# A change to a kernel

A Trainium2 kernel in Tile for eight cores. Each change is traced through the code before it is run; then its result is given, and at the end why.

## The inputs

From the reference program:

~~~python
kernel_name = 'mk_prb_d1_jaxref_r4_0041d0'
~~~

The reference program's inputs, by name, type and shape, before any split over the cores:

~~~text
L0_attn_x: bfloat16 [4, 2048, 256]
L0_attn_w_q: bfloat16 [256, 256]
L0_attn_w_k: bfloat16 [256, 256]
L0_attn_w_v: bfloat16 [256, 256]
L0_attn_w_o: bfloat16 [256, 256]
L0_ffn_weight: bfloat16 [256, 256]
L0_ffn_bias: bfloat16 [256]
L0_ffn_delta_w: bfloat16 [256, 8]
L0_ffn_delta_act: bfloat16 [1]
~~~

## The kernel

This version passes the check below.

~~~python
import math
import concourse.bass as bass
import concourse.tile as tile
from concourse import mybir
F32 = mybir.dt.float32
BF16 = mybir.dt.bfloat16
I16 = mybir.dt.int16
I32 = mybir.dt.int32
ALU = mybir.AluOpType
ACTF = mybir.ActivationFunctionType
AX = mybir.AxisListType
N_CORES = 8
HEADS, HD, D = 16, 16, 256
OWN = 1024
NKT = 16
NHG = 4
LN2 = math.log(2.0)
QSCALE = 0.25 * 128.0 / LN2
EXP_SCALE = LN2 / 128.0
MARGIN = 70.0
SHIFTS = (0, 43, 85)
Y_BIAS = 16045.7606
A_CYCLE = (3, 2)
def plan_groups():
    groups = []
    for b in range(8):
        items = [(kt, h) for kt in range(16) for h in range(4)]
        on_dve = [0] * 4
        for i in range(18):
            n = A_CYCLE[i % 2] + (2 if i == 17 else 1)
            chunk, items = items[:n], items[n:]
            dve = []
            while len(dve) < n - A_CYCLE[i % 2]:
                dve.append(min((it for it in chunk if it not in dve), key=lambda it: on_dve[it[1]]))
                on_dve[dve[-1][1]] += 1
            groups.append([b, [it for it in chunk if it not in dve], dve, i == 17])
        assert not items
    return groups
def input_shard_spec():
    return {"L0_attn_x": (("core_a", "core_b"), None, None)}
def kernel(tc, ins, outs):
    nc = tc.nc
    out = outs[0]
    xf = ins["L0_attn_x"][:, :, :].flatten_outer_dims()
    pid = nc.sync.partition_id()
    cst = tc.alloc_tile_pool(name="cst", bufs=1)
    wrk = tc.alloc_tile_pool(name="wrk", bufs=3)
    pp = tc.alloc_tile_pool(name="pp", bufs=8)
    pd = tc.alloc_tile_pool(name="pd", bufs=5)
    pools = [pd, pp, wrk, cst]
    ps = {"early": tc.alloc_tile_pool(name="ps_early", bufs=8, space=bass.MemoryType.PSUM)}
    def misc_ps(shape, dtype=F32):
        if "early" in ps:
            return ps["early"].tile(shape, dtype, tag="m", name="misc")
        return ps["d"].tile(shape, dtype, tag="d", name="misc")
    x_sb = cst.tile([128, 16, D], BF16, name="x_sb")
    own0 = nc.sync.snap((pid % 2) * OWN)
    oth0 = nc.sync.snap(OWN - (pid % 2) * OWN)
    for g in range(4):
        base = own0 if g < 2 else oth0
        rows = xf[bass.ds(base + (g % 2) * 512, 512), :]
        nc.sync.dma_start(
            out=x_sb[:, g * 4 : g * 4 + 4, :],
            in_=rows.rearrange("(t p) d -> p t d", p=128),
        )
    wraw = {}
    for nm in ("w_k", "w_q", "w_v", "w_o"):
        t = cst.tile([128, 2, D], BF16, name=nm)
        nc.scalar.dma_start(out=t[:], in_=ins["L0_attn_" + nm][:, :].rearrange("(c p) i -> p c i", p=128))
        wraw[nm] = t
    nc.scalar.preload_act_table_set("natural_log_exp_and_others")
    wf_raw = cst.tile([128, 2, D], BF16, name="wf_raw")
    nc.sync.dma_start(out=wf_raw[:], in_=ins["L0_ffn_weight"][:, :].rearrange("(c p) i -> p c i", p=128))
    dwa = cst.tile([128, 17], BF16, name="dwa")
    nc.sync.dma_start(out=dwa[:, 0:16].rearrange("p (c b) -> p c b", c=2),
                      in_=ins["L0_ffn_delta_w"][:, :].rearrange("(c p) i -> p c i", p=128))
    nc.sync.dma_start(out=dwa[:, 16:17],
                      in_=ins["L0_ffn_delta_act"][:].rearrange("(a i) -> a i", a=1).to_broadcast([128, 1]))
    bias_sb = cst.tile([1, D], BF16, name="bias_sb")
    nc.sync.dma_start(out=bias_sb[:], in_=ins["L0_ffn_bias"][:].rearrange("(a i) -> a i", a=1))
    ones_f = cst.tile([128, 128], F32, name="ones_f")
    nc.vector.memset(ones_f[:], 1.0)
    id_f = cst.tile([128, 128], F32, name="id_f")
    ident = cst.tile([128, 128], BF16, name="ident")
    for dst in (ident, id_f):
        nc.gpsimd.affine_select(out=dst[:], in_=ones_f[:], compare_op=ALU.is_equal, fill=0.0, base=0,
                                pattern=[[-1, 128]], channel_multiplier=1)
    eps_t = cst.tile([128, 1], F32, name="eps_t")
    nc.vector.memset(eps_t[:], 1e-5)
    tiny_t = cst.tile([128, 1], F32, name="tiny_t")
    nc.vector.memset(tiny_t[:], 1e-18)
    wqt = cst.tile([128, 2, HEADS, 32], BF16, name="wqt")
    wkt = cst.tile([128, 2, HEADS, 32], BF16, name="wkt")
    e_k = cst.tile([128, 1], F32, name="e_k")
    ones512 = cst.tile([1, 128], BF16, name="ones512")
    v_sb = cst.tile([128, NKT, HEADS, 32], BF16, name="v_sb")
    cpl = cst.tile([128, 8, HEADS, 32], BF16, name="cpl")
    nc.vector.memset(cpl[:], 0.0)
    nc.gpsimd.memset(wkt[:], 0.0)
    nc.gpsimd.memset(wqt[:], 0.0)
    nc.gpsimd.memset(ones512[:], 1.0)
    zeros = cst.tile([128, 32], BF16, name="zeros")
    nc.gpsimd.memset(zeros[:], 0.0)
    nc.gpsimd.memset(v_sb[:, :, :, 16:32], 1.0)
    mv = cst.tile([128, 16, 2], F32, name="mv")
    rstd = cst.tile([128, 16], F32, name="rstd")
    nbias = cst.tile([128, 16], F32, name="nbias")
    xt = cst.tile([128, 2, 2048], BF16, name="xt")
    def bn(g):
        sts = []
        for t in range(4 * g, 4 * g + 4):
            sts.append(wrk.tile([128, 6], F32, tag="bn", name="st", bufs=8))
            nc.vector.bn_stats(sts[-1][:], x_sb[:, t, :])
        for t in range(4):
            nc.vector.bn_aggr(mv[:, 4 * g + t, :], sts[t][:])
    xns = {}
    def normalize(g):
        sl = slice(4 * g, 4 * g + 4)
        lnv = wrk.tile([128, 4], F32, tag="lnv", name="lnv")
        nc.scalar.activation(lnv[:], mv[:, sl, 1], ACTF.Ln, bias=eps_t[:])
        nc.scalar.activation(rstd[:, sl], lnv[:], ACTF.Exp, scale=-0.5)
        nc.vector.scalar_tensor_tensor(nbias[:, sl], mv[:, sl, 0], -1.0, rstd[:, sl], op0=ALU.mult, op1=ALU.mult)
        xns[g] = wrk.tile([128, 4, D], BF16, tag="xn", name="xn_bf", bufs=2)
        for t in range(4 * g, 4 * g + 4):
            eng = nc.vector if t % 4 < 3 else nc.gpsimd
            eng.tensor_scalar(xns[g][:, t - 4 * g, :], x_sb[:, t, :], rstd[:, t : t + 1], nbias[:, t : t + 1],
                              op0=ALU.mult, op1=ALU.add)
    def transpose_x(g):
        tp = misc_ps([128, 2, 512], BF16)
        for i in range(4):
            for fc in range(2):
                nc.tensor.transpose(tp[:, fc, i * 128 : (i + 1) * 128],
                                    xns[g][:, i, fc * 128 : (fc + 1) * 128], ident[:])
        nc.scalar.copy(xt[:, :, g * 512 : (g + 1) * 512], tp[:])
    def transpose_w(src):
        tp = misc_ps([128, 2, D], BF16)
        for fc in range(2):
            for c in range(2):
                nc.tensor.transpose(tp[:, fc, c * 128 : (c + 1) * 128], src[:, c, fc * 128 : (fc + 1) * 128], ident[:])
        return tp
    def simple_t(nm):
        t = cst.tile([128, 2, D], BF16, name=nm + "t")
        nc.scalar.copy(t[:], transpose_w(wraw[nm])[:])
        return t
    def pad_heads(dst, src):
        for fc in range(2):
            nc.gpsimd.tensor_copy(dst[:, fc, :, 0:16], src[:, fc, :].rearrange("p (h d) -> p h d", h=HEADS))
    k2 = cst.tile([128, 16, HEADS], F32, name="k2")
    q2 = cst.tile([128, 8, HEADS], F32, name="q2")
    def norms2(wt, t2, dst):
        ps = misc_ps([128, 2, D])
        for i in range(2):
            t = 2 * t2 + i
            for fc in range(2):
                nc.tensor.matmul(ps[:, i, :], lhsT=xt[:, fc, t * 128 : (t + 1) * 128], rhs=wt[:, fc, :],
                                 start=fc == 0, stop=fc == 1)
        sq = wrk.tile([128, 2, D], F32, tag="sq", name="sq", bufs=4)
        nc.scalar.activation(sq[:], ps[:], ACTF.Square)
        return lambda: nc.vector.tensor_reduce(dst, sq[:].rearrange("p t (h d) -> p t h d", h=HEADS), axis=AX.X,
                                               op=ALU.add)
    def norms_k(t2):
        return norms2(wkf, t2, k2[:, 2 * t2 : 2 * t2 + 2, :])
    def norms_q(t2):
        return norms2(wqf, t2, q2[:, 2 * t2 : 2 * t2 + 2, :])
    lnk = cst.tile([128, HEADS], F32, name="lnk")
    lnq = cst.tile([128, 8, HEADS], F32, name="lnq")
    def shifts():
        kmx = cst.tile([128, HEADS], F32, name="kmx")
        nc.vector.tensor_reduce(kmx[:], k2[:].rearrange("p t h -> p h t"), axis=AX.X, op=ALU.max)
        tp = misc_ps([16, 128])
        yield
        nc.tensor.transpose(tp[:], kmx[:], id_f[:])
        km1 = cst.tile([16, 1], F32, name="km1")
        nc.vector.tensor_reduce(km1[:], tp[:], axis=AX.X, op=ALU.max)
        kd = cst.tile([16, 16], F32, name="kd")
        nc.vector.tensor_scalar_mul(kd[:], id_f[0:16, 0:16], km1[:])
        kb = misc_ps([128, 16])
        nc.tensor.matmul(kb[:], lhsT=ones_f[0:16, :], rhs=kd[:], start=True, stop=True)
        yield
        nc.scalar.activation(lnk[:], kb[:], ACTF.Ln, bias=tiny_t[:])
        nc.vector.tensor_add(lnq[:], lnq[:], lnk[:].unsqueeze(1).to_broadcast([128, 8, HEADS]))
        nc.scalar.activation(lnq[:], lnq[:], ACTF.Exp, scale=0.5)
        nc.vector.tensor_scalar(cpl[:, :, :, 16], lnq[:], -1.0, 4.0 * MARGIN, op0=ALU.mult, op1=ALU.add)
    qts = [cst.tile([128, OWN], BF16, name=f"qt{h}") for h in range(NHG)]
    kts = [cst.tile([128, 2 * OWN], BF16, name=f"kt{h}") for h in range(NHG)]
    def four(w, i, hg):
        return w[:, i, 4 * hg : 4 * hg + 4, :].rearrange("p h d -> p (h d)")
    def proj_k(hg, m, eng):
        pt = misc_ps([128, 512])
        sl = slice(m * 512, (m + 1) * 512)
        for fc in range(2):
            nc.tensor.matmul(pt[:], lhsT=four(wkt, fc, hg), rhs=xt[:, fc, sl], start=fc == 0, stop=fc == 1)
        if eng == "act":
            nc.scalar.activation(kts[hg][:, sl], pt[:], ACTF.Identity, bias=e_k[:])
        else:
            nc.vector.tensor_scalar_add(kts[hg][:, sl], pt[:], e_k[:])
    def proj_q(hg, qb, eng):
        pt = misc_ps([128, 512])
        sl = slice(qb * 512, (qb + 1) * 512)
        nc.tensor.matmul(pt[:], lhsT=four(wqt, 0, hg), rhs=xt[:, 0, sl], start=True, stop=False)
        for t in range(4):
            nc.tensor.matmul(pt[:, t * 128 : (t + 1) * 128], lhsT=four(cpl, qb * 4 + t, hg), rhs=ident[:],
                             start=False, stop=False)
        nc.tensor.matmul(pt[:], lhsT=four(wqt, 1, hg), rhs=xt[:, 1, sl], start=False, stop=True)
        if eng == "act":
            nc.scalar.mul(qts[hg][:, sl], pt[:], QSCALE)
        else:
            nc.vector.tensor_scalar_mul(qts[hg][:, sl], pt[:], QSCALE)
    def proj_v(k2, eng):
        pt = misc_ps([128, 2, D])
        for i in range(2):
            kt = 2 * k2 + i
            for fc in range(2):
                nc.tensor.matmul(pt[:, i, :], lhsT=xt[:, fc, kt * 128 : (kt + 1) * 128], rhs=wvt[:, fc, :],
                                 start=fc == 0, stop=fc == 1)
        src = pt[:].rearrange("p k (h d) -> p (k h) d", h=HEADS)
        dst = v_sb[:, 2 * k2 : 2 * k2 + 2, :, 0:16].rearrange("p k h d -> p (k h) d")
        if eng == "act":
            nc.scalar.copy(dst, src)
        else:
            nc.vector.tensor_copy(dst, src)
    groups = plan_groups()
    d_items = sorted({it for g in groups for it in g[2]})
    v_x = cst.tile([128, len(d_items), 2, NHG, 32], BF16, name="v_x")
    def scaled_v(n):
        kt, h = d_items[n]
        for z in range(2):
            nc.gpsimd.tensor_scalar(v_x[:, n, z, :, :], v_sb[:, kt, h:HEADS:4, :],
                                    2.0 ** (-SHIFTS[z + 1] / 128.0), 0.0, op0=ALU.mult, op1=ALU.add)
    every = cst.tile([128, N_CORES, 4, D], BF16, name="every")
    scaled = every[:].rearrange("p r c d -> p (r c d)").bitcast(F32)
    wft = cst.tile([128, 2, D], BF16, name="wft")
    xq_t = cst.tile([128, 2, OWN], BF16, name="xq_t")
    fac = cst.tile([128, 17], F32, name="fac")
    amax = cst.tile([128, 5, 16], F32, name="amax")
    sc = cst.tile([128, 5, 16], F32, name="sc")
    inv = cst.tile([128, 5, 16], F32, name="inv")
    n_u = 2 * D
    def factors():
        a = cst.tile([128, 17], F32, name="fac_t")
        nc.vector.tensor_scalar(a[:], dwa[:], 8.0, -8.0, op0=ALU.min, op1=ALU.max)
        nc.scalar.activation(a[:], a[:], ACTF.Exp, scale=8.0)
        yield
        nc.vector.tensor_scalar_add(a[:], a[:], 1.0)
        nc.vector.reciprocal(a[:], a[:])
        nc.vector.tensor_scalar(a[:], a[:], -LN2, 0.5 * LN2, op0=ALU.mult, op1=ALU.add)
        nc.scalar.activation(fac[:], a[:], ACTF.Exp)
        yield
    def unit(u):
        return scaled[:, u * n_u : (u + 1) * n_u]
    def blocks3(ap):
        return ap.rearrange("p (b k) -> p b k", k=32)
    wf3 = wf_raw[:].rearrange("p c (b k) -> p (c b) k", k=32)
    def ffn_scales():
        nc.vector.tensor_reduce(amax[:, 4, :], wf3, axis=AX.X, op=ALU.max, apply_absolute_value=True)
        for u in range(4):
            for i in range(2):
                t = 2 * u + i
                nc.gpsimd.tensor_scalar(unit(u)[:, i * D : (i + 1) * D], x_sb[:, t, :], rstd[:, t : t + 1],
                                        nbias[:, t : t + 1], op0=ALU.mult, op1=ALU.add)
            yield
            yield
            nc.vector.tensor_reduce(amax[:, u, :], blocks3(unit(u)), axis=AX.X, op=ALU.max, apply_absolute_value=True)
            yield
        nc.vector.tensor_scalar_max(amax[:], amax[:], 1e-30)
        yield
        nc.vector.tensor_single_scalar(amax[:].bitcast(I32), amax[:].bitcast(I32), 0x7F800000, op=ALU.bitwise_and)
        yield
        nc.vector.tensor_scalar_mul(sc[:], amax[:], 0.25)
        yield
        nc.vector.tensor_mul(sc[:, 4, :], sc[:, 4, :], fac[:, 0:16])
        yield
        nc.vector.reciprocal(inv[:], sc[:])
        yield
        nc.vector.tensor_scalar(inv[:, 0:4, :], inv[:, 0:4, :], ifac[:], 0.0, op0=ALU.mult, op1=ALU.add)
        yield
        nc.vector.tensor_scalar_mul(sc[:, 4, :], sc[:, 4, :], fac[:, 16:17])
        yield
    def ffn_unit(u):
        xs = unit(u)
        nc.gpsimd.tensor_mul(blocks3(xs), wf3 if u == 4 else blocks3(xs),
                             inv[:, u, :].unsqueeze(2).to_broadcast([128, 16, 32]))
        yield
        yield
        nc.vector.tensor_scalar(xs, xs, 6.0, -6.0, op0=ALU.min, op1=ALU.max)
        yield
        mg = wrk.tile([128, n_u], I32, tag="mg", name="mg", bufs=2)
        nc.vector.tensor_single_scalar(mg[:], xs.bitcast(I32), 0x7F800000, op=ALU.bitwise_and)
        yield
        nc.vector.tensor_scalar(mg[:].bitcast(F32), mg[:].bitcast(F32), 1.0, 1.5 * 2.0**22, op0=ALU.max, op1=ALU.mult)
        nc.gpsimd.tensor_add(xs, xs, mg[:].bitcast(F32))
        yield
        nc.gpsimd.tensor_sub(xs, xs, mg[:].bitcast(F32))
        yield
        xq = wrk.tile([128, 2, D], BF16, tag="xq", name="xq", bufs=2)
        nc.gpsimd.tensor_mul(blocks3(xq[:].rearrange("p c d -> p (c d)")), blocks3(xs),
                             sc[:, u, :].unsqueeze(2).to_broadcast([128, 16, 32]))
        yield
        yield
        yield
        yield True
        dst = wft[:] if u == 4 else xq_t[:, :, u * n_u // 2 : (u + 1) * n_u // 2]
        nc.vector.tensor_copy(dst, transpose_w(xq)[:])
        yield
    E = mybir.EngineType
    region = tc.manual_schedule(engines={E.PE, E.Activation, E.DVE})
    region.__enter__()
    bn(0)
    fa = factors()
    next(fa)
    wkf = simple_t("w_k")
    wqf = simple_t("w_q")
    pad_heads(wkt, wkf)
    pad_heads(wqt, wqf)
    normalize(0)
    bn(1)
    wvt = simple_t("w_v")
    transpose_x(0)
    normalize(1)
    next(fa)
    ifac = cst.tile([128, 1], F32, name="ifac")
    nc.vector.reciprocal(ifac[:], fac[:, 16:17])
    reds = [norms_k(0), norms_q(0), norms_k(1), norms_q(1)]
    bn(2)
    transpose_x(1)
    for f in reds:
        f()
    normalize(2)
    reds = [norms_k(2), norms_q(2), norms_k(3), norms_q(3)]
    bn(3)
    transpose_x(2)
    proj_v(0, "act")
    proj_v(1, "act")
    for f in reds:
        f()
    normalize(3)
    reds = [norms_k(4), norms_k(5)]
    proj_v(2, "act")
    proj_v(3, "act")
    transpose_x(3)
    for f in reds:
        f()
    nc.scalar.activation(lnq[:], q2[:], ACTF.Ln, bias=tiny_t[:])
    nc.vector.tensor_reduce(e_k[:], id_f[:, 16:128:32], axis=AX.X, op=ALU.add)
    for f in [norms_k(6), norms_k(7)]:
        f()
    sh = shifts()
    next(sh)
    wot = simple_t("w_o")
    for m in range(4):
        proj_k(0, m, "act")
    next(sh)
    proj_v(4, "dve")
    for m in range(2):
        proj_k(1, m, "act")
    for _ in sh:
        pass
    proj_q(0, 0, "dve")
    proj_v(5, "act")
    proj_v(6, "dve")
    proj_v(7, "act")
    for m in range(2, 4):
        proj_k(1, m, "act")
    proj_q(1, 0, "dve")
    for h in (2, 3):
        for m in range(4):
            proj_k(h, m, "act" if m % 2 else "dve")
        proj_q(h, 0, "act" if h == 2 else "dve")
    warm = misc_ps([128, 512])
    for _ in range(4):
        nc.tensor.matmul(warm[:], lhsT=ident[:], rhs=xt[:, 0, 0:512], start=True, stop=True)
    for n in range(len(d_items)):
        scaled_v(n)
    ps.pop("early").release()
    ps["a"] = tc.alloc_tile_pool(name="ps_a", bufs=1, space=bass.MemoryType.PSUM)
    ps["d"] = tc.alloc_tile_pool(name="ps_d", bufs=2, space=bass.MemoryType.PSUM)
    ps["o"] = tc.alloc_tile_pool(name="ps_o", bufs=1, space=bass.MemoryType.PSUM)
    pools[:0] = [ps["o"], ps["d"], ps["a"]]
    recips = cst.tile([128, 8, 4, 4], F32, name="recips")
    lsum = cst.tile([128, 8, 4, 4], F32, name="lsum")
    attn = [cst.tile([128, 4, D], BF16, name=f"attn{qb}") for qb in range(2)]
    a_ps, d_ps = {}, {}
    o_tiles = {}
    pv_queue = []
    pv_state = {"blk": 0, "done": 0}
    d_state = {"y": None, "items": []}
    def qk(ps_ap, b, kt, h):
        qb, hg = b // NHG, b % NHG
        r = slice(32 * h, 32 * h + 32)
        nc.tensor.matmul(ps_ap, lhsT=kts[hg][r, kt * 128 : (kt + 1) * 128],
                         rhs=qts[hg][r, qb * 512 : (qb + 1) * 512], start=True, stop=True)
    def emit_qk(g, again=0):
        b, ah, dh, _ = groups[g]
        t = ps["a"].tile([128, A_CYCLE[g % 2], 512], F32, tag=f"a{g % 2}", name="s_a")
        a_ps[g] = t
        for _ in range(1 + again):
            for i, (kt, h) in enumerate(ah):
                qk(t[:, i, :], b, kt, h)
        d_ps[g] = []
        for kt, h in dh:
            d_ps[g].append(ps["d"].tile([128, 512], F32, tag="d", name="s_d"))
            qk(d_ps[g][-1][:], b, kt, h)
    def flush_d(g, b):
        y, its = d_state["y"], d_state["items"]
        if not its:
            return
        hg, n = b % NHG, len(its)
        nc.vector.tensor_single_scalar(y[1][:, 0:n, :], y[0][:, 0:n, :], SHIFTS[1], op=ALU.add)
        nc.gpsimd.tensor_scalar(y[2][:, 0:n, :], y[0][:, 0:n, :], 1.0, float(SHIFTS[2]), op0=ALU.mult, op1=ALU.add)
        for z, lag in enumerate((1, 2, 5)):
            for k, (kt, h) in enumerate(its):
                v = v_sb[:, kt, 4 * hg + h, :] if z == 0 else v_x[:, d_items.index((kt, h)), z - 1, hg, :]
                pv_queue.append((g + lag, b, h, v, y[z][:, k, :].bitcast(BF16)))
        d_state["items"] = []
    def emit_d(g):
        b, _, dh, last = groups[g]
        for it, t in zip(dh, d_ps.pop(g)):
            if not d_state["items"]:
                d_state["y"] = [pd.tile([128, 2, 512], I16, tag=f"y{z}", name=f"y{z}") for z in range(3)]
            n = len(d_state["items"])
            d_state["items"].append(it)
            nc.vector.tensor_scalar(d_state["y"][0][:, n, :], t[:], Y_BIAS, 0.0, op0=ALU.add, op1=ALU.max)
            if len(d_state["items"]) == 2:
                flush_d(g, b)
        if last:
            flush_d(g, b)
    def emit_exp(g):
        b, ah, _, _ = groups[g]
        hg, n = b % NHG, len(ah)
        pt = pp.tile([128, n, 512], BF16, tag=f"p{A_CYCLE[g % 2]}", name="pt", bufs=4)
        nc.scalar.activation(pt[:], a_ps.pop(g)[:, 0:n, :], ACTF.Exp, scale=EXP_SCALE)
        for i, (kt, h) in enumerate(ah):
            pv_queue.append((g + 1, b, h, v_sb[:, kt, 4 * hg + h, :], pt[:, i, :]))
    def pv_total(b, h):
        return NKT + 2 * sum(it[1] == h for g in groups if g[0] == b for it in g[2])
    def emit_pv(g, limit):
        b = pv_state["blk"]
        if b not in o_tiles:
            o_tiles[b] = [ps["o"].tile([128, 512], F32, tag="o", name="o_acc"), [0] * 4]
        o, done = o_tiles[b]
        ready = [[x for x in pv_queue if x[0] <= g and x[1] == b and x[2] == h] for h in range(4)]
        left = [pv_total(b, h) - done[h] for h in range(4)]
        finishing = all(len(ready[h]) == left[h] for h in range(4))
        n = max(left) if finishing else min(limit, min(len(r) for r in ready))
        if not finishing:
            n = min([n] + [x - 1 for x in left])
        for k in range(n):
            for h in range(4):
                if k >= len(ready[h]):
                    continue
                x = ready[h][k]
                pv_queue.remove(x)
                done[h] += 1
                nc.tensor.matmul(o[32 * h : 32 * h + 32, :], lhsT=x[3], rhs=x[4], start=done[h] == 1,
                                 stop=done[h] == pv_total(b, h))
        if not finishing:
            for k in range(limit - n if min(done) > 0 else 0):
                for h in range(4):
                    nc.tensor.matmul(o[32 * h : 32 * h + 32, :], lhsT=zeros[:], rhs=xt[:, 0, 0:512], start=False, stop=False)
            return False
        pv_state["blk"] = b + 1
        return True
    def norm_copy(b):
        osb = wrk.tile([128, 512], BF16, tag="osb", name="osb", bufs=2)
        nc.vector.tensor_copy(osb[:], o_tiles[b][0][:])
        return osb
    def norm_rest(b, osb):
        qb, hg = b // NHG, b % NHG
        del o_tiles[b]
        nt = misc_ps([128, 4, 4, 17])
        pick = ident[:].rearrange("p (h d) -> p h d", h=4)[:, :, 0:17]
        for c in range(4):
            nc.tensor.matmul(nt[:, c, :, :], lhsT=osb[:, c * 128 : (c + 1) * 128], rhs=pick, start=True, stop=True)
        nc.vector.tensor_scalar_max(lsum[:, b, :, :], nt[:, :, :, 16], 1e-36)
        nc.vector.reciprocal(recips[:, b, :, :], lsum[:, b, :, :])
        nc.vector.tensor_mul(
            attn[qb][:, :, 4 * hg * HD : (4 * hg + 4) * HD].rearrange("p c (a b) -> p c a b", a=4),
            nt[:, :, :, 0:16], recips[:, b, :, :].unsqueeze(3).to_broadcast([128, 4, 4, 16]))
    mine = [cst.tile([128, 4, D], BF16, name=f"mine{qb}") for qb in range(2)]
    out_v = out[:, :, :].flatten_outer_dims().rearrange("(r q c p) d -> q p r c d", r=N_CORES, q=2, c=4, p=128)
    def out_tiles(qb):
        tp = misc_ps([128, 4, 2, 128], BF16)
        for c in range(4):
            for fc in range(2):
                nc.tensor.transpose(tp[:, c, fc, :], attn[qb][:, c, fc * 128 : (fc + 1) * 128], ident[:])
        at = wrk.tile([128, 4, 2, 128], BF16, tag="at", name="at", bufs=2)
        nc.vector.tensor_copy(at[:], tp[:])
        yield True
        for c2 in range(2):
            ps = misc_ps([128, 2, D])
            for i in range(2):
                c = 2 * c2 + i
                tok = slice((qb * 4 + c) * 128, (qb * 4 + c + 1) * 128)
                for fc in range(2):
                    nc.tensor.matmul(ps[:, i, :], lhsT=xq_t[:, fc, tok], rhs=wft[:, fc, :], start=fc == 0, stop=False)
                nc.tensor.matmul(ps[:, i, :], lhsT=ones512[:], rhs=bias_sb[:], start=False, stop=False)
                for fc in range(2):
                    nc.tensor.matmul(ps[:, i, :], lhsT=at[:, c, fc, :], rhs=wot[:, fc, :], start=False, stop=fc == 1)
            nc.vector.tensor_add(mine[qb][:, 2 * c2 : 2 * c2 + 2, :], ps[:],
                                 x_sb[:, qb * 4 + 2 * c2 : qb * 4 + 2 * c2 + 2, :])
            yield c2 == 0
    def send(qb):
        with tc.collective(replica_groups=[list(range(N_CORES))], shared_outs=[every[:]], sems=1) as cc:
            (recv,) = cc.sems
            inc = cc.remote_dma_broadcast_einops(
                every[:].rearrange("p r c d -> p r (c d)"), mine[qb][:].rearrange("p c d -> p (c d)"),
                remote_sem=recv, repeat="R p f -> S p R f")
            cc.wait_inc(recv, inc, acquire=[every[:]])
        for r in range(N_CORES):
            nc.sync.dma_start(out=out_v[qb][:, r, :, :], in_=every[:, r, :, :])
    norm_done = [False]
    sent = [False]
    def side_q():
        for _ in range(8):
            yield
        for hg in range(4):
            yield True
            proj_q(hg, 1, "dve")
            for _ in range(8):
                yield
    def side_ffn():
        for _ in range(4):
            yield
        yield from ffn_scales()
        chains.append([side_units(0, 2, 4), None])
        yield from side_units(1, 3)
        while not norm_done[0] or len(chains) > 1:
            yield
        yield True
        yield from out_tiles(0)
        send(0)
        sent[0] = True
    def side_units(*us):
        for u in us:
            yield from ffn_unit(u)
    chains = [[c, next(c)] for c in (side_q(), side_ffn())]
    def side_step(bank):
        for i, c in enumerate(chains):
            if bank or not c[1]:
                chains.append(chains.pop(i))
                try:
                    c[1] = next(c[0])
                except StopIteration:
                    chains.remove(c)
                return
    ng = len(groups)
    if True:
        emit_qk(0)
        finished = None
        for g in range(ng + 8):
            if g < ng:
                emit_d(g)
                emit_exp(g)
            if g + 1 < ng:
                emit_qk(g + 1, 1 if finished is not None and finished[2] == g - 1 else 0)
            bank = g + 1 >= ng or len(groups[g + 1][2]) < 2
            if finished is not None and finished[2] < g - 1 and bank:
                norm_rest(*finished[:2])
                norm_done[0] = finished[0] >= NHG - 1
                finished = None
                bank = False
            if pv_state["blk"] < 2 * NHG and emit_pv(g, 2):
                blk = pv_state["blk"] - 1
                finished = (blk, norm_copy(blk), g)
            if g < ng:
                side_step(bank)
        assert not pv_queue and finished is None and sent[0]
        for _ in out_tiles(1):
            pass
    region.__exit__(None, None, None)
    send(1)
    for pl in pools:
        pl.release()
~~~

## The check

Each version is built for the chip and then run in the instruction-level simulator with its race detector on. The run must end, and the outputs must be finite and agree with the reference within bounds. A version can fail by a data race, a semaphore race, a deadlock, NaN or inf, wrong values, a read of memory that it has not written, or a refusal by the build. The simulator fills memory that was never written with NaN and refuses most reads of bytes that still belong to an earlier tile. Tile gives a tile its slot at its first write; tiles of one tag take their slots in the order in which the code first writes them, while other ready work may be reordered; a deadlock over slots is found when the kernel is built.

## Change 1, to the kernel above

~~~diff
--- before.py
+++ after.py
@@ -11,6 +11,7 @@
 AX = mybir.AxisListType
 N_CORES = 8
 HEADS, HD, D = 16, 16, 256
+BANK = "bank"
 OWN = 1024
 NKT = 16
 NHG = 4
@@ -66,7 +67,7 @@
     wraw = {}
     for nm in ("w_k", "w_q", "w_v", "w_o"):
         t = cst.tile([128, 2, D], BF16, name=nm)
-        nc.scalar.dma_start(out=t[:], in_=ins["L0_attn_" + nm][:, :].rearrange("(c p) i -> p c i", p=128))
+        (nc.scalar if nm in ("w_k", "w_q") else nc.sync).dma_start(out=t[:], in_=ins["L0_attn_" + nm][:, :].rearrange("(c p) i -> p c i", p=128))
         wraw[nm] = t
     nc.scalar.preload_act_table_set("natural_log_exp_and_others")
     wf_raw = cst.tile([128, 2, D], BF16, name="wf_raw")
@@ -114,11 +115,13 @@
         for t in range(4):
             nc.vector.bn_aggr(mv[:, 4 * g + t, :], sts[t][:])
     xns = {}
-    def normalize(g):
+    def rstds(g):
         sl = slice(4 * g, 4 * g + 4)
         lnv = wrk.tile([128, 4], F32, tag="lnv", name="lnv")
         nc.scalar.activation(lnv[:], mv[:, sl, 1], ACTF.Ln, bias=eps_t[:])
         nc.scalar.activation(rstd[:, sl], lnv[:], ACTF.Exp, scale=-0.5)
+    def normalize(g):
+        sl = slice(4 * g, 4 * g + 4)
         nc.vector.scalar_tensor_tensor(nbias[:, sl], mv[:, sl, 0], -1.0, rstd[:, sl], op0=ALU.mult, op1=ALU.mult)
         xns[g] = wrk.tile([128, 4, D], BF16, tag="xn", name="xn_bf", bufs=2)
         for t in range(4 * g, 4 * g + 4):
@@ -258,8 +261,7 @@
                 t = 2 * u + i
                 nc.gpsimd.tensor_scalar(unit(u)[:, i * D : (i + 1) * D], x_sb[:, t, :], rstd[:, t : t + 1],
                                         nbias[:, t : t + 1], op0=ALU.mult, op1=ALU.add)
-            yield
-            yield
+            yield 3
             nc.vector.tensor_reduce(amax[:, u, :], blocks3(unit(u)), axis=AX.X, op=ALU.max, apply_absolute_value=True)
             yield
         nc.vector.tensor_scalar_max(amax[:], amax[:], 1e-30)
@@ -280,8 +282,7 @@
         xs = unit(u)
         nc.gpsimd.tensor_mul(blocks3(xs), wf3 if u == 4 else blocks3(xs),
                              inv[:, u, :].unsqueeze(2).to_broadcast([128, 16, 32]))
-        yield
-        yield
+        yield 3
         nc.vector.tensor_scalar(xs, xs, 6.0, -6.0, op0=ALU.min, op1=ALU.max)
         yield
         mg = wrk.tile([128, n_u], I32, tag="mg", name="mg", bufs=2)
@@ -289,86 +290,76 @@
         yield
         nc.vector.tensor_scalar(mg[:].bitcast(F32), mg[:].bitcast(F32), 1.0, 1.5 * 2.0**22, op0=ALU.max, op1=ALU.mult)
         nc.gpsimd.tensor_add(xs, xs, mg[:].bitcast(F32))
-        yield
+        yield 2
         nc.gpsimd.tensor_sub(xs, xs, mg[:].bitcast(F32))
         yield
         xq = wrk.tile([128, 2, D], BF16, tag="xq", name="xq", bufs=2)
         nc.gpsimd.tensor_mul(blocks3(xq[:].rearrange("p c d -> p (c d)")), blocks3(xs),
                              sc[:, u, :].unsqueeze(2).to_broadcast([128, 16, 32]))
-        yield
-        yield
-        yield
-        yield True
+        yield 3
+        yield BANK
         dst = wft[:] if u == 4 else xq_t[:, :, u * n_u // 2 : (u + 1) * n_u // 2]
         nc.vector.tensor_copy(dst, transpose_w(xq)[:])
         yield
     E = mybir.EngineType
     region = tc.manual_schedule(engines={E.PE, E.Activation, E.DVE})
     region.__enter__()
+    nc.vector.tensor_reduce(e_k[:], id_f[:, 16:128:32], axis=AX.X, op=ALU.add)
     bn(0)
-    fa = factors()
-    next(fa)
+    rstds(0)
+    bn(1)
     wkf = simple_t("w_k")
     wqf = simple_t("w_q")
     pad_heads(wkt, wkf)
     pad_heads(wqt, wqf)
     normalize(0)
-    bn(1)
-    wvt = simple_t("w_v")
+    rstds(1)
+    bn(2)
     transpose_x(0)
     normalize(1)
+    rstds(2)
+    bn(3)
+    transpose_x(1)
+    reds = [norms_k(0), norms_q(0)]
+    normalize(2)
+    rstds(3)
+    reds += [norms_k(1), norms_q(1)]
+    transpose_x(2)
+    normalize(3)
+    for f in reds:
+        f()
+    reds = [norms_k(2), norms_q(2), norms_k(3), norms_q(3)]
+    nc.scalar.activation(lnq[:], q2[:], ACTF.Ln, bias=tiny_t[:])
+    transpose_x(3)
+    for f in reds:
+        f()
+    reds = [norms_k(4), norms_k(5), norms_k(6), norms_k(7)]
+    wvt = simple_t("w_v")
+    for f in reds:
+        f()
+    fa = factors()
+    sh = shifts()
+    next(sh)
+    for m in range(3):
+        proj_k(0, m, "act")
+    next(sh)
+    next(fa)
+    proj_v(0, "act")
+    proj_v(1, "act")
+    for _ in sh:
+        pass
+    proj_k(0, 3, "act")
+    proj_v(2, "act")
+    proj_q(0, 0, "dve")
+    proj_v(3, "act")
+    proj_v(4, "dve")
+    proj_v(5, "act")
+    proj_v(6, "dve")
+    proj_v(7, "act")
+    wot = simple_t("w_o")
     next(fa)
     ifac = cst.tile([128, 1], F32, name="ifac")
     nc.vector.reciprocal(ifac[:], fac[:, 16:17])
-    reds = [norms_k(0), norms_q(0), norms_k(1), norms_q(1)]
-    bn(2)
-    transpose_x(1)
-    for f in reds:
-        f()
-    normalize(2)
-    reds = [norms_k(2), norms_q(2), norms_k(3), norms_q(3)]
-    bn(3)
-    transpose_x(2)
-    proj_v(0, "act")
-    proj_v(1, "act")
-    for f in reds:
-        f()
-    normalize(3)
-    reds = [norms_k(4), norms_k(5)]
-    proj_v(2, "act")
-    proj_v(3, "act")
-    transpose_x(3)
-    for f in reds:
-        f()
-    nc.scalar.activation(lnq[:], q2[:], ACTF.Ln, bias=tiny_t[:])
-    nc.vector.tensor_reduce(e_k[:], id_f[:, 16:128:32], axis=AX.X, op=ALU.add)
-    for f in [norms_k(6), norms_k(7)]:
-        f()
-    sh = shifts()
-    next(sh)
-    wot = simple_t("w_o")
-    for m in range(4):
-        proj_k(0, m, "act")
-    next(sh)
-    proj_v(4, "dve")
-    for m in range(2):
-        proj_k(1, m, "act")
-    for _ in sh:
-        pass
-    proj_q(0, 0, "dve")
-    proj_v(5, "act")
-    proj_v(6, "dve")
-    proj_v(7, "act")
-    for m in range(2, 4):
-        proj_k(1, m, "act")
-    proj_q(1, 0, "dve")
-    for h in (2, 3):
-        for m in range(4):
-            proj_k(h, m, "act" if m % 2 else "dve")
-        proj_q(h, 0, "act" if h == 2 else "dve")
-    warm = misc_ps([128, 512])
-    for _ in range(4):
-        nc.tensor.matmul(warm[:], lhsT=ident[:], rhs=xt[:, 0, 0:512], start=True, stop=True)
     for n in range(len(d_items)):
         scaled_v(n)
     ps.pop("early").release()
@@ -485,20 +476,17 @@
                 nc.tensor.transpose(tp[:, c, fc, :], attn[qb][:, c, fc * 128 : (fc + 1) * 128], ident[:])
         at = wrk.tile([128, 4, 2, 128], BF16, tag="at", name="at", bufs=2)
         nc.vector.tensor_copy(at[:], tp[:])
-        yield True
-        for c2 in range(2):
-            ps = misc_ps([128, 2, D])
-            for i in range(2):
-                c = 2 * c2 + i
-                tok = slice((qb * 4 + c) * 128, (qb * 4 + c + 1) * 128)
-                for fc in range(2):
-                    nc.tensor.matmul(ps[:, i, :], lhsT=xq_t[:, fc, tok], rhs=wft[:, fc, :], start=fc == 0, stop=False)
-                nc.tensor.matmul(ps[:, i, :], lhsT=ones512[:], rhs=bias_sb[:], start=False, stop=False)
-                for fc in range(2):
-                    nc.tensor.matmul(ps[:, i, :], lhsT=at[:, c, fc, :], rhs=wot[:, fc, :], start=False, stop=fc == 1)
-            nc.vector.tensor_add(mine[qb][:, 2 * c2 : 2 * c2 + 2, :], ps[:],
-                                 x_sb[:, qb * 4 + 2 * c2 : qb * 4 + 2 * c2 + 2, :])
-            yield c2 == 0
+        yield BANK
+        for c in range(4):
+            ps = misc_ps([128, D])
+            tok = slice((qb * 4 + c) * 128, (qb * 4 + c + 1) * 128)
+            for fc in range(2):
+                nc.tensor.matmul(ps[:], lhsT=xq_t[:, fc, tok], rhs=wft[:, fc, :], start=fc == 0, stop=False)
+            nc.tensor.matmul(ps[:], lhsT=ones512[:], rhs=bias_sb[:], start=False, stop=False)
+            for fc in range(2):
+                nc.tensor.matmul(ps[:], lhsT=at[:, c, fc, :], rhs=wot[:, fc, :], start=False, stop=fc == 1)
+            nc.vector.tensor_add(mine[qb][:, c, :], ps[:], x_sb[:, qb * 4 + c, :])
+            yield None if c == 3 else BANK
     def send(qb):
         with tc.collective(replica_groups=[list(range(N_CORES))], shared_outs=[every[:]], sems=1) as cc:
             (recv,) = cc.sems
@@ -510,38 +498,46 @@
             nc.sync.dma_start(out=out_v[qb][:, r, :, :], in_=every[:, r, :, :])
     norm_done = [False]
     sent = [False]
-    def side_q():
-        for _ in range(8):
-            yield
+    def side_proj():
+        for hg in (1, 2, 3):
+            for m in range(4):
+                yield BANK
+                proj_k(hg, m, "dve")
+                yield 2
+            yield BANK
+            proj_q(hg, 0, "dve")
+            yield 2
         for hg in range(4):
-            yield True
+            yield BANK
             proj_q(hg, 1, "dve")
-            for _ in range(8):
-                yield
+            yield 2
     def side_ffn():
-        for _ in range(4):
-            yield
+        yield 8
         yield from ffn_scales()
-        chains.append([side_units(0, 2, 4), None])
+        chains.append([side_units(0, 2, 4), None, 0])
         yield from side_units(1, 3)
         while not norm_done[0] or len(chains) > 1:
             yield
-        yield True
+        yield BANK
         yield from out_tiles(0)
         send(0)
         sent[0] = True
     def side_units(*us):
         for u in us:
             yield from ffn_unit(u)
-    chains = [[c, next(c)] for c in (side_q(), side_ffn())]
-    def side_step(bank):
+    first = [side_proj(), None, 0]
+    chains = [first, [side_ffn(), None, 0]]
+    def side_step(g, bank):
         for i, c in enumerate(chains):
-            if bank or not c[1]:
-                chains.append(chains.pop(i))
+            if g >= c[2] and (bank or c[1] != BANK):
+                if c is not first:
+                    chains.append(chains.pop(i))
                 try:
                     c[1] = next(c[0])
                 except StopIteration:
                     chains.remove(c)
+                    return
+                c[2] = g + c[1] if isinstance(c[1], int) else g + 1
                 return
     ng = len(groups)
     if True:
@@ -563,7 +559,7 @@
                 blk = pv_state["blk"] - 1
                 finished = (blk, norm_copy(blk), g)
             if g < ng:
-                side_step(bank)
+                side_step(g, bank)
         assert not pv_queue and finished is None and sent[0]
         for _ in out_tiles(1):
             pass
~~~

### Trace

1. The diff, hunk by hunk, without judgement:
 - `BANK = "bank"` is a new string constant.
 - `w_v` and `w_o` load on `nc.sync`; `w_k` and `w_q` stay on `nc.scalar`.
 - `normalize` is split into `rstds(g)` (tile `lnv`, buffer `rstd`) and `normalize(g)` (`nbias`, `xns[g]`).
 - `ffn_scales` and `ffn_unit` yield integers, None or `BANK`.
 - The prologue is reordered: the `e_k` reduce, `bn`, `rstds`, `transpose_x`, `norms_k`/`norms_q`, the `lnq` Ln, `shifts`, `factors` and the `proj_*` calls. `warm` and the projections of head groups 1 to 3 leave the prologue.
 - `out_tiles` runs four `[128, D]` PSUM tiles of tag `d` instead of two `[128, 2, D]`.
 - `side_proj` replaces `side_q`; `side_step(g, bank)` has a due time in `c[2]`.

2. Weight loads. Each tile still has one writer, its DMA, and Tile sets the semaphore for the reader. `wvt = simple_t("w_v")` precedes every `proj_v`; `wot` precedes the `early` release. No operand becomes illegal.

3. Does the normalize split read an unwritten `rstd`? The order is `bn(0)`, `rstds(0)`, `bn(1)`, ..., `normalize(0)`, `rstds(1)`, `bn(2)`, `transpose_x(0)`, `normalize(1)`. Each `rstds(g)` follows `bn(g)`, which fills `mv`, and precedes `normalize(g)`. The last ones are `bn(3)` after `rstds(2)`, then `rstds(3)` after `normalize(2)`, then `normalize(3)`. Tag `xn` has two slots: `normalize(2)` comes after `transpose_x(0)`, `normalize(3)` after `transpose_x(1)`. Tag `bn` has 8 slots and each group's four are consumed in its own `bn`.

4. `e_k` first on VectorE: `id_f` is written by the GpSimd `affine_select` emitted earlier, so the read has a writer.

5. Tag `sq`, four slots. The reduces are deferred lambdas. The first four are `norms_k(0)`, `norms_q(0)`, `norms_k(1)`, `norms_q(1)`; then `for f in reds: f()` releases them. The next four, `norms_k(2)`, `norms_q(2)`, `norms_k(3)`, `norms_q(3)`, fill the same slots and are reduced before `norms_k(4)` to `norms_k(7)` begin. Never more than four are live, so no slot cycle arises here.

6. Which lambdas write `q2` before the Ln reads it? `norms_q(t2)` returns a lambda whose `tensor_reduce` writes `q2[:, 2 * t2 : 2 * t2 + 2, :]`; calling `norms_q` issues only the matmuls and the `Square`. In the new order:
 - `for f in reds: f()` runs the reduces of t2 = 0 and 1, writing `q2[:, 0:4, :]`.
 - `reds = [norms_k(2), norms_q(2), norms_k(3), norms_q(3)]` issues matmul and Square only.
 - `nc.scalar.activation(lnq[:], q2[:], ACTF.Ln, bias=tiny_t[:])` reads all of `q2`, t from 0 to 7.
 - `transpose_x(3)`, then `for f in reds: f()` writes `q2[:, 4:8, :]`.

 So entries 4 to 7 (4 × 16 fp32 = 256 bytes per partition) are written only after the Ln in program order.

7. Could scheduling put the later reduces first? Tile orders accesses from the trace: the Ln is a reader emitted before those writes, so the writes become write-after-read successors of it. The region is also under `manual_schedule` for PE, Activation and DVE. The reduces therefore wait for the Ln.

8. Is there any other writer of `q2[:, 4:8, :]`? `q2 = cst.tile([128, 8, HEADS], F32, name="q2")` has no memset; the memsets cover `cpl`, `wkt`, `wqt`, `ones512`, `zeros`, part of `v_sb`, `ones_f`, `eps_t` and `tiny_t`. `cst` has bufs=1 and a tag by name, so no earlier tile owned those bytes. They are never written before the read, and hold the simulator's NaN fill. In the earlier version the Ln followed the reduces of `norms_q(3)`; that order is gone.

9. Does the value matter? `lnq[:, 4:8, :]` takes part in `tensor_add`, `Exp`, and `cpl[:, :, :, 16]`; `proj_q(hg, 1, ...)` multiplies `cpl` for qb*4+t = 4 to 7 into `qts`. Every query of the second half is affected, so the fault is not dead data.

10. Side scheduling. Is `kts[1]` complete before `emit_qk(18)`, issued at g=17? `first` has priority. At g=0 it yields `BANK`; g=1 runs `proj_k(1,0)`, due 3; g=3 and 4 serve m=1, g=6 and 7 m=2, g=9 and 10 m=3, g=12 and 13 `proj_q(1,0)`. `bank` is False only when the next group has two DVE items (g%18 = 16) or after `norm_rest` (g=24, 42, ...).
 - hg=2: g=15, blocked at 16, `proj_k(2,0)` at 17, then 20, 23, 26, `proj_q(2,0)` at 29; needed by 34.
 - hg=3: 32, 35, 38, 41, `proj_q(3,0)` at 44; needed by 52.
 - `proj_q(0,1)` at 47 is ahead of `emit_qk(72)` at g=71; the last runs at 56 and the chain ends at 58.

11. FFN chain. It starts at g=2 with due 10, and gets one free trip in three: steps at 11, 14, 16, 21, 24, 27, ..., `sc` last at 54. Units start at 57 and 59. Five units of eight calls, at least 13 trips each, three in series, end near g=105; `out_tiles(0)` and `send(0)` follow well before 143, so `sent[0]` holds. `fac` and `ifac` are made in the prologue.

12. PSUM in the loop: `ps_a` 3 + 2 banks, `ps_d` 2, `ps_o` 1, in total 8. The new `[128, D]` tile pads to one bank of tag `d`. As the Trainium skill's PSUM page says, a group's first matmul clears the bits of its bank and quadrants; one group per bank is open here, so nothing is disturbed.

13. Weighing: everything but step 6 closes. The early Ln reads 256 bytes per partition of `q2` that no instruction has written, on every schedule and early in the run. NaN in the second-half queries is a consequence of that read; if only the value were noticed it would surface as NaN. The forecast is a failure by reading memory never written.

Verdict before the run: it reads memory that it has not written, or goes out of bounds (chance of passing: 3 in 100).

### Result

The version read memory that it had not written, or went out of bounds.

~~~text
concourse.bass_interp.WorkerFailure: Worker process crashed during simulation: 1 (exit code 1), 2 (exit code 1), 3 (exit code 1), 4 (exit code 1), 5 (exit code 1), 6 (exit code 1), 7 (exit code 1), 8 (exit code 1)
Worker 1 raised RuntimeError: Attempt to read data for sbuf tensor q2_160 (id: 31) accessed memory that's partially uninitialized
(The other workers' errors are in this exception's `raised`, and on stderr.)
~~~

## Trying a fix

Step 6 found it, and step 8 ruled out another writer: the message's `q2_160` (id 31), "partially uninitialized" on worker 1, is `q2`, whose entries 4 to 7 lack their reduces at the moved Ln. The Ln has to follow the second `for f in reds:` loop.

~~~diff
--- before.py
+++ after.py
@@ -330,8 +330,8 @@
         f()
     reds = [norms_k(2), norms_q(2), norms_k(3), norms_q(3)]
-    nc.scalar.activation(lnq[:], q2[:], ACTF.Ln, bias=tiny_t[:])
     transpose_x(3)
     for f in reds:
         f()
+    nc.scalar.activation(lnq[:], q2[:], ACTF.Ln, bias=tiny_t[:])
     reds = [norms_k(4), norms_k(5), norms_k(6), norms_k(7)]
     wvt = simple_t("w_v")
~~~

All eight entries of `q2` are then written before the Ln, and `shifts` still reads `lnq` later. ScalarE now waits there for VectorE reduces whose four `Square` results are already issued ahead of it, so no cycle over `sq` arises. No tile or byte is added. The remaining risk is a fault in the new side schedule that the early crash hid; a recount of its projection deadlines and tag `d` banks finds none. Chance of passing: 89 in 100.

The patched version passed the check.

The run confirms that the Ln had only to follow the second reduce loop; the patched version was not run on a chip. The patch cures the fault and keeps the rest of the reordered prologue. It gives up the Ln's place ahead of `transpose_x(3)`, and Activation now meets its wait for the reduces before the `Square`s of `norms_k(4)` to `norms_k(7)`. Any place after that loop and before `for _ in sh:` would also do.

## Why change 1 failed

The deciding rule is in the code: a deferred reduce writes when its lambda is called, not when `norms_q` is called. Before the change the Ln followed the calls of all four q lambdas, and that order alone protected it. A chip would take leftover SBUF bytes as the second-half query norms and feed them through `lnq` and `cpl` into the shifts of `proj_q(hg, 1, ...)`, so it is harmed too (not run).

The trace in hindsight. The forecast before the first run was right. Step 6 decided it by separating the issue of `norms_q` from the call of its lambda; step 7 showed that no scheduling rescues the order, and step 8 that no other writer exists. One sentence of step 12 is too broad: "one group per bank is open here" holds for tag `d`, but `o_acc` keeps four groups open in its one bank, one per 32-partition quadrant through `o[32 * h : 32 * h + 32, :]`. The rule quoted there clears bits by bank and quadrant, so these groups stay apart and the conclusion of the step stands. Recounted and holding: 256 bytes, the side trips at 47 and 56, and eight PSUM banks. The end near g=105 in step 11 is an estimate. The patched version differs from the failing one only in the place of the Ln, so its pass clears, for the simulator, the doubts closed in steps 2 to 5 and 10 to 12.

To carry over. When a prologue with deferred writes (returned lambdas) is reordered, list for each read of what they write which lambdas have been called by then, and check that together with any other earlier writers they cover every slice that it reads.
